# A change to a kernel

A Trainium2 kernel in raw Bass. Each change is traced through the code before it is run; then its result is given, and at the end why.

## The inputs

From the reference program:

~~~python
kernel_name = 'mk_macaron_d1_jaxref_r8_23a6ed'
~~~

The reference program's inputs, by name, type and shape:

~~~text
L0_attn_x: float32 [8, 1024, 128]
L0_attn_ln_scale: float32 [128]
L0_attn_ln_bias: float32 [128]
L0_attn_W_hidden: float32 [128, 512]
L0_attn_b_hidden: float32 [512]
L0_attn_W_qk: float32 [128, 128]
L0_attn_b_qk: float32 [128]
L0_attn_os_weight: float32 [2, 128]
L0_attn_os_bias: float32 [2, 128]
L0_attn_W_out: float32 [256, 128]
L0_attn_b_out: float32 [128]
L0_ffn_gate_w: float32 [8, 128]
L0_ffn_gate_b: float32 [8]
L0_ffn_w1: float32 [8, 128, 176]
L0_ffn_b1: float32 [8, 176]
L0_ffn_w3: float32 [8, 128, 176]
L0_ffn_b3: float32 [8, 176]
L0_ffn_w2: float32 [8, 176, 128]
L0_ffn_b2: float32 [8, 128]
L0_ffn_sw1: float32 [128, 176]
L0_ffn_sb1: float32 [176]
L0_ffn_sw3: float32 [128, 176]
L0_ffn_sb3: float32 [176]
L0_ffn_sw2: float32 [176, 128]
L0_ffn_sb2: float32 [128]
~~~

## The kernel

This version passes the check below. Parts that the changes do not touch are left out, as marked.

~~~python
from contextlib import ExitStack
import numpy as np
import concourse.bass as bass
from concourse import mybir
F32 = mybir.dt.float32
F32R = mybir.dt.float32r
I32 = mybir.dt.int32
ALU = mybir.AluOpType
ACT = mybir.ActivationFunctionType
AX = mybir.AxisListType
B, N, D = 8, 1024, 128
E, H, HID = 8, 176, 256
P = 128
HALF = N // 2
TT = HALF // P
NR = E * H // P
NBL = -(-(E + 1) * H // P)
# ... lines 18 to 24 stand in the diff
TINY = 2.0 ** -120
C_B1, C_B3 = 0, NBL
C_SB2 = 2 * NBL
C_LNS, C_LNB, C_BQK, C_BG = C_SB2 + 1, C_SB2 + 2, C_SB2 + 3, C_SB2 + 4
C_QW, C_KW, C_QB, C_KB = C_BG + 2, C_BG + 3, C_BG + 4, C_BG + 5
# ... lines 30 to 44 left out
def reach(eng, sem, count):
    if count.turn is None:
        if count.first > 0:
            eng.wait_ge(sem, count.first)
    else:
        assert count.first > 0
        eng.wait_ge(sem, count.turn * count.step + count.first)
class Chunk:
    def __init__(self, q, r, b, half, ffn):
        self.q, self.r, self.b, self.half, self.ffn = q, r, b, half, ffn
class Norm:
    def __init__(self, u, i, kind, source, b, half, r=None, q=None):
        self.u, self.i, self.kind, self.source, self.b, self.half, self.r, self.q = u, i, kind, source, b, half, r, q
# ... lines 58 to 63 stand in the diff
    second = Norm(Count(1), Count(1), "ffn", "xin", Count(0), 1, Count(1), Count(0))
    att = Norm(Count(2), Count(2), "att", "xa", Count(0), 0)
    following = Norm(Count(3), Count(4), "ffn", "xin", Count(1), 0, Count(2), Count(1))
    return c, first, second, att, following
def phases_of_turn(turn):
    q, u, i = Count(2, 4, turn), Count(4, 5, turn), Count(5, 6, turn)
    b, last = Count(1, 1, turn), Count(0, 1, turn)
    c = [Chunk(q + k, q + k, b if k < 2 else last, k % 2, 1 if k < 2 else 2) for k in range(4)]
    preps = [
        Norm(u, i, "ffn", "xin", b, 1, q + 1, q),
        Norm(u + 1, i + 1, "ffn", "xb", last, 0, q + 2, q + 1),
        Norm(u + 2, i + 2, "ffn", "xb", last, 1, q + 3, q + 2),
        Norm(u + 3, i + 3, "att", "xa", b, 0),
    ]
    following = Norm(u + 4, i + 5, "ffn", "xin", b + 1, 0, q + 4, q + 3)
    return c, preps, b, following
def phases_after():
# ... lines 81 to 83 left out
    second = Norm(Count(u + 1), Count(i + 1), "ffn", "xb", b, 1, Count(q + 2), Count(q))
    first.table, second.table = c[0].q, c[1].q
    return c, first, second
def build(nc, x, cols, consts, sel, w1, w3, w2, wsmall, b2, bv, out):
    with ExitStack() as ctx:
        def sb(name, shape, dt=F32):
            return ctx.enter_context(nc.sbuf_tensor(name, shape, dt))
        def sem(name):
            return ctx.enter_context(nc.semaphore(name))
        ring = [ctx.enter_context(nc.psum_tensor(f"ring{k}", [P, HALF], F32)) for k in range(4)]
        rwb = ctx.enter_context(nc.psum_tensor("rwb", [P, HALF], F32))
        y = ctx.enter_context(nc.psum_tensor("y", [P, HALF], F32))
        tn = ctx.enter_context(nc.psum_tensor("tn", [P, HALF], F32))
        tp = ctx.enter_context(nc.psum_tensor("tp", [P, HALF], F32))
        w1_h, w1_l = sb("w1_h", [P, HW], F32R), sb("w1_l", [P, HW], F32R)
        w3_h, w3_l = sb("w3_h", [P, HW], F32R), sb("w3_l", [P, HW], F32R)
        w2_h, w2_l = sb("w2_h", [P, HW], F32R), sb("w2_l", [P, HW], F32R)
        WS = 2 * HID + D + 2 * D + E
        ws_h, ws_l = sb("ws_h", [P, WS], F32R), sb("ws_l", [P, WS], F32R)
        O_QK, O_OUT, O_GW = 2 * HID, 2 * HID + D, 2 * HID + 3 * D
# ... lines 104 to 106 left out
        bv_f = sb("bv_f", [2, HID])
        bv_h, bv_lo = sb("bv_h", [2, HID], F32R), sb("bv_lo", [2, HID], F32R)
# ... lines 109 to 112 left out
        ident, before = const[:, 0:P], const[:, P:P + E * E]
        ones_f = const[0:2, P + E * E:]
        xin, xa, xb = sb("xin", [P, KT * D]), sb("xa", [P, KT * D]), sb("xb", [P, KT * D])
        res = sb("res", [P, KT * D])
        st, mv = sb("st", [P, KT, 6]), sb("mv", [P, KT, 2])
        vv, ri, t1, t2 = sb("vv", [P, KT]), sb("ri", [P, KT], I32), sb("t1", [P, KT]), sb("t2", [P, KT])
# ... lines 119 to 121 left out
        mx, sm, rc = sb("mx", [P, TT]), sb("sm", [P, TT]), sb("rc", [P, TT])
        lg, sl, dn, ex, sc, bi = (sb(k, [P, TT, E]) for k in ("lg", "sl", "dn", "ex", "sc", "bi"))
        diff = sb("diff", [P, TT, E * E])
        gt, eq = sb("gt", [P, TT, E * E]), sb("eq", [P, TT, E * E])
        rank, rw = sb("rank", [P, TT, E]), sb("rw", [P, TT, E])
        rwh = sb("rwh", [P, TT, E], F32R)
        rw3 = sb("rw3", [P, TT, P])
# ... lines 129 to 132 left out
        p_h = [sb(f"p_h{k}", [P, HALF], F32R) for k in range(4)]
        p_l = [sb(f"p_l{k}", [P, HALF], F32R) for k in range(4)]
        ys = sb("ys", [P, HALF])
        axf = sb("axf", [P, HALF])
        ax_h, ax_l = sb("ax_h", [P, N], F32R), sb("ax_l", [P, N], F32R)
        scratch = sb("scratch", [P, 5 * N])
        qkf, kqt = scratch[:, 0:N], scratch[:, N:2 * N]
        vf, gate = scratch[:, 2 * N:3 * N], scratch[:, 3 * N:5 * N]
        k_h, k_l = sb("k_h", [P, N], F32R), sb("k_l", [P, N], F32R)
        q_h, q_l = sb("q_h", [P, N], F32R), sb("q_l", [P, N], F32R)
        v_h, v_l = sb("v_h", [P, KT * HID], F32R), sb("v_l", [P, KT * HID], F32R)
        o_f, o_h, o_l = sb("o_f", [P, N]), sb("o_h", [P, N], F32R), sb("o_l", [P, N], F32R)
# ... lines 145 to 156 left out
        w3_done, w1_done, rwb_done, w2_done = sem("w3_done"), sem("w1_done"), sem("rwb_done"), sem("w2_done")
# ... lines 158 to 161 left out
        item_done, item_read = sem("item_done"), sem("item_read")
        kqf_done, kq_hi, kq_lo = sem("kqf_done"), sem("kq_hi"), sem("kq_lo")
        vh_done, vl_done = sem("vh_done"), sem("vl_done")
        a_done, ah_done, al_done, av_done = sem("a_done"), sem("ah_done"), sem("al_done"), sem("av_done")
# ... lines 166 to 169 left out
        def half(t, h):
            return t[:, h * HALF:(h + 1) * HALF]
        def tile(t, k):
            return t[:, k * P:(k + 1) * P]
# ... lines 174 to 176 left out
        acc = [y, tp]
# ... lines 178 to 180 left out
        def _(sp):
# ... lines 182 to 187 left out
            for h in range(2):
                sp.dma_start(half(res, h)[0:2 * E, :], half(sel, h)).then_inc(stored[h], 16)
            sp.dma_start(xa[0:2 * E, 0:E * H - N], sel[:, N:]).then_inc(w_loaded[6], 16)
# ... lines 191 to 200 left out
            def turn(t, batch, following):
                reach(sp, x1_done, Count(4, 4, t))
                sp.dma_start(xin[:], x_dram[following]).then_inc(x_loaded, 16)
                for h in range(2):
                    reach(sp, x1_done, Count(5 + h, 4, t))
                    sp.dma_start(half(out_dram[batch], h), half(res, h)).then_inc(stored[h], 16)
            with sp.Fori(0, B - 2) as t:
                turn(t, t, t + 2)
            last = 4 * (B - 2)
            sp.wait_ge(x1_done, last + 4)
            sp.dma_start(xin[:], x_dram[0]).then_inc(x_loaded, 16)
            for h in range(2):
                sp.wait_ge(x1_done, last + 5 + h)
                sp.dma_start(half(out_dram[B - 2], h), half(res, h)).then_inc(stored[h], 16)
            for h in range(2):
                sp.wait_ge(x1_done, 4 * B - 1 + h)
                sp.dma_start(half(out_dram[B - 1], h), half(res, h)).then_inc(stored[h], 16)
# ... lines 218 to 221 left out
        def _(pe):
            mm = nc.tensor.matmul
            def product(out, a_h, a_l, b_h, b_l, start=True, stop=True):
                mm(out, a_h, b_h, start=start, stop=False)
                mm(out, a_l, b_h, start=False, stop=False)
                return mm(out, a_h, b_l, start=False, stop=stop)
            def turn_x(n, h=0):
# ... lines 229 to 233 left out
                elif n.before_kind == "att":
                    reach(pe, axf_done, n.before)
                for k in range(TT):
                    last = nc.tensor.transpose(tile(tn, k), tile(xn, k), ident)
                last.then_inc(xt_done, 1)
            def logits(n):
                reach(pe, xl_done, n.r + 1)
                xh, xl = xt_h[n.r.mod(2)], xt_l[n.r.mod(2)]
                for k in range(TT):
                    last = product(tn[:, k * E:(k + 1) * E], tile(xh, k), tile(xl, k),
                                   ws_h[:, O_GW:O_GW + E], ws_l[:, O_GW:O_GW + E])
                last.then_inc(lg_done, 1)
            def turn_route(n):
                reach(pe, table_step, n.table * TABLE_STEPS + TABLE_STEPS)
                for k in range(TT):
                    last = nc.tensor.transpose(tile(tn, k), rw3[:, k, :], ident)
                last.then_inc(rt_done, 1)
            def down(ch, j):
# ... lines 252 to 256 left out
                product(y[:], tile(w2_h, j), tile(w2_l, j), p_h[n.mod(4)][:], p_l[n.mod(4)][:],
                        start=False, stop=(j == NBL - 1)).then_inc(w2_done, 1)
            def turn_y(ch):
                reach(pe, ys_done, ch.q + 1)
                reach(pe, x1_done, ch.q)
                for k in range(TT):
                    last = nc.tensor.transpose(tile(tp, k), tile(ys, k), ident)
# ... lines 264 to 274 stand in the diff
                if h == 0 and j % 2 == 0:
                    reach(pe, vl_done, b * TT + j // 2 + 1)
                reach(pe, al_done, b * (2 * KT) + m + 1)
                for k in range(2):
# ... lines 279 to 285 stand in the diff
                for k in range(2):
                    reach(pe, o_split, b * 4 + 2 * h + k + 1)
                    w = slice(O_OUT + k * D, O_OUT + (k + 1) * D)
                    last = product(zbank[h][:], ws_h[:, w], ws_l[:, w], half(o_h, k), half(o_l, k),
                                   start=(k == 0), stop=(k == 1))
                last.then_inc(z_done, 1)
            def turn_z(b, h):
                reach(pe, zs_done, b * 2 + h + 1)
# ... lines 294 to 313 stand in the diff
                        if j == 1 and before == "att":
                            reach(pe, x2_done, att_b * 2 + 1)
# ... lines 316 to 322 stand in the diff
                        if j == LAG and before == "att":
                            reach(pe, og_read, att_b * 4 + 3)
                        down(ch, j - LAG)
                    elif pending and before == "ffn":
                        down(ch.before, NBL - LAG + j)
                    elif pending and before == "att":
                        values(att_b, 2 * KT - LAG + j)
                    if j == 0:
                        turn_route(ch.norm)
                    if pending and before == "ffn" and j == 3:
                        turn_y(ch.before)
                    if pending and before == "att" and j == 8:
                        project(att_b, 1)
                    if pending and before == "att" and j == 10:
                        turn_z(att_b, 1)
                    if prep and j == (5 if prep.kind == "ffn" else 6):
                        turn_x(prep)
                    if prep and prep.kind == "att" and j == 8:
                        turn_x(prep, 1)
                    if prep and prep.kind == "ffn" and j == 7:
# ... lines 343 to 347 left out
            def attention(b, last_chunk, pending, prep):
                q = last_chunk.q
                for h in range(2):
# ... lines 351 to 353 left out
                    product(ring[h][:], ws_h[:, O_QK:O_QK + D], ws_l[:, O_QK:O_QK + D],
                            half(ax_h, h), half(ax_l, h)).then_inc(item_done, 1)
                if pending:
                    down(last_chunk, NBL - 3)
                reach(pe, g_done, q * NBL + NBL)
                for k in range(TT):
# ... lines 360 to 366 stand in the diff
                        mm(o, tile(ax_h, xs), ws_l[:, 0:HID], start=False, stop=False)
                        last = mm(o, ones[:], bv_h[:], start=False, stop=True)
                    last.then_inc(item_done, 1)
                    if pending and k == 1:
# ... lines 371 to 385 stand in the diff
                        reach(pe, x1_done, q + 1)
                    if m >= LAG:
                        values(b, m - LAG)
                    if m == 3:
                        turn_x(prep)
# ... lines 391 to 396 left out
            def attention_rest(b):
                for m in range(2 * KT - LAG, 2 * KT):
# ... lines 399 to 408 left out
        def _(act):
            act_fn = nc.scalar.activation
            def copy_x(n, h=0):
                reach(act, xt_done, n.i + h + 1)
                if n.kind == "ffn":
                    reach(act, w1_done, n.q * NBL)
                    act_fn(xt_h[n.r.mod(2)][:], tn[:], ACT.Copy).then_inc(xh_done, 1)
                else:
                    reach(act, axl_done, n.b * 2 + h)
                    act_fn(axf[:], tn[:], ACT.Identity, bias=c(C_LNB), scale=c(C_LNS)).then_inc(axf_done, 1)
            def silu_logits(n):
                reach(act, route_step, n.r * ROUTE_STEPS + 2)
                act_fn(sl[:], lg[:], ACT.Silu).then_inc(sl_done, 1)
            def copy_route(n):
                reach(act, rt_done, n.table + 1)
                reach(act, w2_done, n.q * NBL)
                act_fn(rwt[n.r.mod(2)][:], tn[0:3 * E, :], ACT.Copy).then_inc(rt_copied, 1)
            def up(ch, j, before):
# ... lines 427 to 433 stand in the diff
                    .then_inc(u_done, 1)
            def silu(ch, j):
                n = ch.q * NBL + j
                reach(act, g_done, n + 1)
                if j < NR:
                    act_fn(g[n.mod(4)][:], g[n.mod(4)][:], ACT.Silu).then_inc(s_done, 1)
                else:
                    reach(act, lo_done, n - 1)
                    act_fn(p[n.mod(2)][:], g[n.mod(4)][:], ACT.Silu).then_inc(s_done, 1)
            def high(ch, j, before=None):
                n = ch.q * NBL + j
                if j < NR:
                    reach(act, p_done, ch.q * NR + j + 1)
# ... lines 447 to 453 stand in the diff
            def half_y(ch):
# ... lines 455 to 461 stand in the diff
                    if prep and prep.kind == "ffn" and j == 9:
                        silu_logits(prep)
                    if j >= 1:
                        silu(ch, j - 1)
                    elif pending and before == "ffn":
                        silu(ch.before, NBL - 1)
                    up(ch, j, before)
                    if prep and j == (6 if prep.kind == "ffn" else 7):
                        copy_x(prep)
                    if prep and prep.kind == "att" and j == 9:
                        copy_x(prep, 1)
                    if j >= 1:
                        high(ch, j - 1, before)
                    elif pending and before == "ffn":
                        high(ch.before, NBL - 1)
                    if j == 0:
                        copy_route(ch.norm)
                    if pending and before == "att" and j == 9:
                        bias_z(ch.att_b, 1)
# ... lines 481 to 484 left out
            def bias_z(b, h):
                reach(act, z_done, b * 2 + h + 1)
                if h == 0:
                    reach(act, yt_done, ys_uses_before(b))
                else:
                    reach(act, zt_done, b * 2 + 1)
# ... lines 491 to 497 stand in the diff
                elif k < 2 + TT:
# ... lines 499 to 515 stand in the diff
                item(b, 0)
                if pending:
                    high(last_chunk, NBL - 1)
# ... lines 519 to 532 stand in the diff
                        silu_logits(prep)
                    if m == 15:
                        bias_z(b, 0)
            def start():
                for dst, src, k in ((ws_h[:], xb[:, 0:WS], 2), (w3_h[:], stage[1], 3), (w1_h[:], stage[0], 4),
                                    (w2_h[:], stage[2], 5)):
                    act.wait_ge(w_loaded[k], 16)
                    act_fn(dst, src, ACT.Copy).then_inc(copies_done, 1)
# ... lines 541 to 548 left out
        def _(dve):
# ... lines 550 to 552 left out
            def norm(n, part):
                at = n.u * NORM_STEPS
                src = sources(n)
                tiles = TT * len(n.halves)
                if n.kind == "ffn":
                    src = half(src, n.half)
                if part == 0:
                    reach(dve, norm_step, at)
                    if n.source == "xin" and n.half == 0:
# ... lines 562 to 564 left out
                    if n.source == "xb":
                        reach(dve, x2_done, n.b * 2 + n.half + 1)
                    for k in range(TT):
                        last = v.bn_stats(st[:, k, :], tile(src, k))
                    if n.kind == "ffn":
                        last.then_inc(norm_step, 1)
                elif part == "second":
                    for k in range(TT, tiles):
                        last = v.bn_stats(st[:, k, :], tile(src, k))
                    last.then_inc(norm_step, 1)
                elif part == 1:
# ... lines 576 to 578 left out
                    for k in range(tiles):
                        last = v.bn_aggr(mv[:, k, :], st[:, k, :])
                    last.then_inc(norm_step, 1)
                elif part == 2:
                    reach(dve, norm_step, at + 2)
                    one, two = (1.0, EPS) if n.kind == "ffn" else (1.0 + EPS, EPS * EPS)
                    v.tensor_scalar(vv[:, 0:tiles], mv[:, 0:tiles, 1], one, two, ALU.mult, ALU.add).then_inc(norm_step, 1)
# ... lines 586 to 589 left out
                    v.tensor_scalar(ri[:, 0:tiles], ri[:, 0:tiles], -1.0, float(0x5F3759DF), ALU.mult, ALU.add)\
                        .then_inc(norm_step, 1)
                elif part <= 5:
                    k = at + 5 + 3 * (part - 3)
                    r, t1_, t2_ = ri[:, 0:tiles].bitcast(F32), t1[:, 0:tiles], t2[:, 0:tiles]
                    reach(dve, norm_step, k)
                    v.scalar_tensor_tensor(t1_, r, -0.5, r, ALU.mult, ALU.mult).then_inc(norm_step, 1)
                    reach(dve, norm_step, k + 1)
                    v.tensor_tensor(t2_, t1_, vv[:, 0:tiles], ALU.mult).then_inc(norm_step, 1)
                    reach(dve, norm_step, k + 2)
                    v.scalar_tensor_tensor(r, t2_, 1.5, r, ALU.add, ALU.mult).then_inc(norm_step, 1)
                else:
                    h = part - 6
                    reach(dve, norm_step, at + NORM_STEPS)
                    reach(dve, xt_done, n.i + h)
                    for k in range(TT):
                        t = h * TT + k
                        last = v.tensor_scalar(tile(xn, k), tile(src, t), mv[:, t, 0:1],
                                               ri[:, t:t + 1].bitcast(F32), ALU.subtract, ALU.mult)
                    last.then_inc(xn_ready, 1)
            def low_x(n):
                reach(dve, xh_done, n.r + 1)
                k = n.r.mod(2)
                v.tensor_tensor(xt_l[k][:], tn[:], xt_h[k][:].bitcast(F32), ALU.subtract).then_inc(xl_done, 1)
            def high_ax(n, h):
                reach(dve, axf_done, n.b * 2 + h + 1)
                v.tensor_copy(half(ax_h, h), axf[:]).then_inc(axh_done, 1)
            def wide(t):
                return t[:].unsqueeze(2).to_broadcast([P, TT, E])
            def route(n, part):
                at = n.r * ROUTE_STEPS
                if part == 0:
                    l3 = tn[:, 0:TT * E].rearrange("p (t e) -> p t e", e=E)
# ... lines 623 to 626 left out
                    v.tensor_tensor(lg[:], l3, wide(mx), ALU.subtract).then_inc(route_step, 1)
                elif part == 1:
                    reach(dve, sl_done, n.r + 1)
                    v.scalar_tensor_tensor(dn[:], lg[:], TINY, sl[:], ALU.subtract, ALU.subtract)\
# ... lines 631 to 634 left out
                    v.scalar_tensor_tensor(ex[:], sl[:], TINY, dn[:], ALU.subtract, ALU.mult)\
                        .then_inc(route_step, 1)
                elif part == 2:
# ... lines 638 to 642 left out
                    v.tensor_tensor(sc[:], ex[:], wide(rc), ALU.mult).then_inc(route_step, 1)
                    reach(dve, route_step, at + 8)
                    gb = col[:, C_GB:C_GB + E].unsqueeze(1).to_broadcast([P, TT, E])
                    v.tensor_tensor(bi[:], sc[:], gb, ALU.add).then_inc(route_step, 1)
                elif part == 3:
                    mine = bi[:].unsqueeze(3).to_broadcast([P, TT, E, E])
                    other = bi[:].unsqueeze(2).to_broadcast([P, TT, E, E])
                    first = before.unsqueeze(1).to_broadcast([P, TT, E * E])
                    reach(dve, route_step, at + 9)
                    v.tensor_tensor(diff[:].rearrange("p t (e f) -> p t e f", f=E), other, mine, ALU.subtract)\
                        .then_inc(route_step, 1)
                    reach(dve, route_step, at + 10)
                    v.scalar_tensor_tensor(eq[:], diff[:], 0.0, first, ALU.is_equal, ALU.mult)\
                        .then_inc(route_step, 1)
                elif part == 4:
# ... lines 658 to 662 left out
                elif part == 5:
# ... lines 664 to 666 left out
                    v.scalar_tensor_tensor(rw[:], rank[:], 2.0, sc[:], ALU.is_lt, ALU.mult).then_inc(table_step, 1)
                    reach(dve, table_step, made + 1)
                    v.tensor_copy(rwh[:], rw[:]).then_inc(table_step, 1)
                else:
                    reach(dve, table_step, n.table * TABLE_STEPS + 2)
                    reach(dve, rt_done, n.table)
                    high = rwh[:].bitcast(F32).unsqueeze(2).to_broadcast([P, TT, 2, E])
                    v.tensor_copy(rw3[:, :, 0:4 * E].rearrange("p t (k e) -> p t k e", e=2 * E)[:, :, :, 0:E], high)\
                        .then_inc(table_step, 1)
                    v.tensor_tensor(rw3[:, :, E:2 * E], rw[:], rwh[:].bitcast(F32), ALU.subtract)\
                        .then_inc(table_step, 1)
            def product(ch, j, before):
                n = ch.q * NBL + j
# ... lines 680 to 686 stand in the diff
                    reach(dve, p_done, done)
                v.scalar_tensor_tensor(g[n.mod(4)][:], ring[2 * n.mod(2) + 1][:], c(C_B1 + j), u[n.mod(2)][:],
                                       ALU.add, ALU.mult).then_inc(g_done, 1)
            def weigh(ch, j):
                n = ch.q * NBL + j
# ... lines 692 to 694 left out
                v.tensor_tensor(p[n.mod(2)][:], g[n.mod(4)][:], rwb[:], ALU.mult).then_inc(p_done, 1)
            def residual(ch):
                reach(dve, yt_done, ch.q + 1)
                src, dst = (xin, xa) if ch.ffn == 1 else (xb, res)
                if ch.ffn == 2:
                    reach(dve, stored[ch.half], ch.b * 16 + 16)
                else:
                    reach(dve, x2_done, ch.b * 2 + ch.half - 1)
# ... lines 703 to 709 stand in the diff
            def split_o(b, h, part):
                if part == 0:
                    reach(dve, og_read, b * 4 + 2 * h + 2)
                    reach(dve, z_done, b * 2 + h)
                    v.tensor_copy(o_h[:], o_f[:]).then_inc(oh_done, 1)
                else:
                    reach(dve, oh_done, b * 2 + h + 1)
                    for k in range(2):
                        v.tensor_tensor(half(o_l, k), half(o_f, k), half(o_h, k).bitcast(F32), ALU.subtract)\
                            .then_inc(o_split, 1)
            def residual_z(b, h):
# ... lines 721 to 730 stand in the diff
                    if 1 <= j <= NR:
                        weigh(ch, j - 1)
                    if prep and prep.kind == "ffn" and j == 12:
                        route(prep, 4)
                    product(ch, j, before)
# ... lines 736 to 743 stand in the diff
                            split_o(ch.att_b, 1, 0)
                        if j == 11:
                            residual_z(ch.att_b, 1)
                    if prep and prep.kind == "ffn":
                        for part in {0: (0,), 1: (1, 2), 2: (3,), 3: (4, 5), 4: (6,)}.get(j, ()):
                            norm(prep, part)
                        if j == 6:
                            low_x(prep)
                        if 8 <= j < 12:
                            route(prep, j - 8)
                        if j == 12:
# ... lines 755 to 764 stand in the diff
                w, bb = (C_KW, C_KB) if k % 2 == 0 else (C_QW, C_QB)
                v.tensor_scalar(half(kqt, k % 2), half(qkf, k // 2), c(w), c(bb), ALU.mult, ALU.add)\
                    .then_inc(kqf_done, 1)
                reach(dve, kqf_done, b * 4 + k + 1)
                v.tensor_copy(half((k_h, q_h)[k % 2], k // 2), half(kqt, k % 2)).then_inc(kq_hi, 1)
            def split_v(b, k):
                cut = slice(k * HALF, (k + 1) * HALF)
                reach(dve, item_read, b * RING + 2 + k + 1)
                v.tensor_copy(v_h[:, cut], half(vf, k % 2)).then_inc(vh_done, 1)
                reach(dve, vh_done, b * TT + k + 1)
# ... lines 775 to 820 stand in the diff
                gate_o(b, 1, 1)
                split_o(b, 1, 0)
                residual_z(b, 1)
            def prepare(n):
                for k in range(7):
                    norm(n, k)
                low_x(n)
                for k in range(7):
                    route(n, k)
            def prepare_att(n):
                for k in (0, "second", 1, 2, 3, 4, 5, 6, 7):
                    norm(n, k)
                    if k == 6:
                        high_ax(n, 0)
                high_ax(n, 1)
            def start():
                dve.wait_ge(w_loaded[1], 16)
                v.tensor_scalar(hb2[:], c(C_SB2), 0.5, None, ALU.mult).then_inc(split_done, 1)
# ... lines 839 to 846 left out
                v.tensor_tensor(b2_lo[:], b2_f[:], b2_h[:].bitcast(F32), ALU.subtract).then_inc(split_done, 1)
                v.tensor_tensor(bv_lo[:], bv_f[:], bv_h[:].bitcast(F32), ALU.subtract).then_inc(split_done, 1)
# ... lines 849 to 851 left out
                v.tensor_copy(sel_sb[:, 0:N], res[0:2 * E, 0:N])
                v.tensor_copy(sel_sb[:, N:], xa[0:2 * E, 0:E * H - N]).then_inc(split_done, 1)
                for k, (dst, src, hi) in enumerate(((ws_l[:], xb[:, 0:WS], ws_h), (w3_l[:], stage[1], w3_h),
                                                    (w1_l[:], stage[0], w1_h), (w2_l[:], stage[2], w2_h))):
                    dve.wait_ge(copies_done, k + 1)
                    v.tensor_tensor(dst, src, hi[:].bitcast(F32), ALU.subtract).then_inc(split_done, 1)
# ... lines 858 to 860 left out
        def _(pool):
            gp = nc.gpsimd
            def low(ch, j):
                n = ch.q * NBL + j
                reach(pool, hi_done, n + 1)
                gp.tensor_tensor(p_l[n.mod(4)][:], p[n.mod(2)][:], p_h[n.mod(4)][:].bitcast(F32),
                                 ALU.subtract).then_inc(lo_done, 1)
            def low_ax(n, h):
# ... lines 869 to 882 stand in the diff
                low(ch, NBL - 1)
            def low_o(b, h, k):
                reach(pool, oh_done, b * 2 + h + 1)
                gp.tensor_tensor(half(o_l, k), half(o_f, k), half(o_h, k).bitcast(F32), ALU.subtract)\
                    .then_inc(o_split, 1)
            def low_kq(b, k):
                reach(pool, kq_hi, b * 4 + k + 1)
                hi, lo = ((k_h, k_l), (q_h, q_l))[k % 2]
                gp.tensor_tensor(half(lo, k // 2), half(kqt, k % 2), half(hi, k // 2).bitcast(F32),
# ... lines 892 to 908 stand in the diff
            link_chunks_and_run(pool, ffn, ffn_rest, attention, attention_rest,
                                prepare=lambda n: None, prepare_att=lambda n: (low_ax(n, 0), low_ax(n, 1)),
                                start=lambda: pool.wait_ge(w_loaded[0], 16))
SPLITS = 11
# ... lines 913 to 916 left out
def link_chunks_and_run(eng, ffn, ffn_rest, attention, attention_rest, prepare, prepare_att, start):
    def follow(n, before_kind, before):
        n.before_kind, n.before = before_kind, before
        return n
    start()
    c, first, second, att, following = phases_before()
    c[1].before = c[0]
    follow(first, None, None)
    follow(second, "ffn", Count(1))
    follow(att, "ffn", Count(2))
    follow(following, "att", Count(2))
    att.q_of_source = Count(1)
    c[0].norm, c[1].norm = first, second
    prepare(first)
    ffn(c[0], None, False, second)
    ffn(c[1], "ffn", True, None)
    ffn_rest(c[1])
    prepare_att(att)
    attention(Count(0), c[1], False, following)
    with eng.Fori(0, B - 1) as turn:
        c, preps, b, following = phases_of_turn(turn)
        for k in range(1, 4):
            c[k].before = c[k - 1]
        c[0].att_b = b - 1
        for k in range(4):
            follow(preps[k], "ffn", c[k].r + 1)
            c[k].norm = preps[k - 1]
        c[0].norm = Norm(None, None, "ffn", "xin", b, 0, c[0].r, c[0].q - 1)
        c[0].norm.after_att = True
        follow(following, "att", b * 2 + 2)
# ... lines 947 to 953 stand in the diff
    c[1].before = c[0]
    follow(first, "ffn", c[0].q)
    follow(second, "ffn", c[1].q)
    attention_rest(Count(B - 1))
    c[0].norm, c[1].norm = first, second
    prepare(first)
    ffn(c[0], "att", False, second)
    ffn(c[1], "ffn", True, None)
    ffn_rest(c[1])
def kernel(L0_attn_x, L0_attn_ln_scale, L0_attn_ln_bias, L0_attn_W_hidden, L0_attn_b_hidden, L0_attn_W_qk,
# ... lines 964 to 982 left out
    one_cols = [L0_ffn_sb2, L0_attn_ln_scale, L0_attn_ln_bias, L0_attn_b_qk, bh[HID:HID + P], bh[HID + P:],
# ... lines 984 to 987 left out
    before = np.tril(np.ones((E, E), np.float32), -1).reshape(1, E * E)
# ... lines 989 to 993 left out
    arrays = {
        "x": arr(L0_attn_x), "cols": arr(cols), "consts": arr(consts), "sel": arr(sel),
        "w1": arr(wide(L0_ffn_w1, L0_ffn_sw1)), "w3": arr(wide(L0_ffn_w3, L0_ffn_sw3)), "w2": arr(down),
        "wsmall": arr(wsmall), "b2": arr(L0_ffn_b2), "bv": arr(bh[:HID].reshape(1, HID)),
    }
    nc = bacc.Bacc("TRN2", target_bir_lowering=False, num_devices=1)
    args = [nc.dram_tensor(k, a.shape, mybir.dt.from_np(a.dtype), kind="ExternalInput").ap()
            for k, a in arrays.items()]
    out = nc.dram_tensor("out", (B, N, D), F32, kind="ExternalOutput").ap()
# ... lines 1003 to 1005 left out
~~~

## The check

Each version is built for the chip and then run in the instruction-level simulator with its race detector on. The run must end, and the outputs must be finite and agree with the reference within bounds. A version can fail by a data race, a semaphore race, a deadlock, NaN or inf, wrong values, a read of memory that it has not written, or a refusal by the build. The simulator fills memory that was never written with NaN and refuses most reads of bytes that still belong to an earlier tile.

## Change 1, to the kernel above

~~~diff
--- before.py
+++ after.py
@@ -18,7 +18,7 @@
 HW = NBL * P
 KT = N // P
 RING = 2 + TT + 4 + 2 * KT
-SIM0 = RING - 2 * KT
+SIM0 = 2 + TT
 LAG = 3
 NORM_STEPS, ROUTE_STEPS, TABLE_STEPS = 14, 13, 4
 EPS = 1e-5
@@ -58,6 +58,14 @@
         self.table = r
         self.after_att = False
         self.halves = (half,) if kind == "ffn" else (0, 1)
+def score_item(m):
+    return SIM0 + m + min(m, 4)
+def gate_item(k):
+    return SIM0 + 2 * k + 1
+def bank_of(item):
+    return (item if item < SIM0 else item + 2) % 4
+def read_before(item):
+    return item - 3 if item < SIM0 or item >= SIM0 + 2 else item - 1
 def phases_before():
     c = [Chunk(Count(k), Count(k), Count(0), k, 1) for k in range(2)]
     first = Norm(Count(0), Count(0), "ffn", "xin", Count(0), 0, Count(0), Count(-1))
@@ -264,11 +272,18 @@
                 last.then_inc(yt_done, 1)
             def scores(b, m):
                 h, j = divmod(m, KT)
-                item = SIM0 + m
+                item = score_item(m)
                 if m in (0, KT // 2, KT):
                     reach(pe, kq_lo, b * 4 + {0: 2, KT // 2: 3, KT: 4}[m])
-                reach(pe, item_read, b * RING + item - 3)
-                product(ring[item % 4][:], tile(k_h, j), tile(k_l, j), half(q_h, h), half(q_l, h))\
+                reach(pe, item_read, b * RING + read_before(item))
+                product(ring[bank_of(item)][:], tile(k_h, j), tile(k_l, j), half(q_h, h), half(q_l, h))\
+                    .then_inc(item_done, 1)
+            def gate_product(b, k):
+                hb, h = divmod(k, 2)
+                item = gate_item(k)
+                reach(pe, item_read, b * RING + read_before(item))
+                w = slice(HID + hb * P, HID + (hb + 1) * P)
+                product(ring[bank_of(item)][:], ws_h[:, w], ws_l[:, w], half(ax_h, h), half(ax_l, h))\
                     .then_inc(item_done, 1)
             def values(b, m):
                 h, j = divmod(m, KT)
@@ -279,7 +294,7 @@
                     if m == KT:
                         reach(pe, og_read, b * 4 + k + 1)
                     cut = slice(j * HID + k * P, j * HID + (k + 1) * P)
-                    last = product(acc[k][:], v_h[:, cut], v_l[:, cut], p_h[m % 4][:], p_l[m % 4][:],
+                    last = product(acc[k][:], v_h[:, cut], v_l[:, cut], p_h[(m + 1) % 4][:], p_l[(m + 1) % 4][:],
                                    start=(j == 0), stop=(j == KT - 1))
                 last.then_inc(av_done, 1)
             def project(b, h):
@@ -294,20 +309,22 @@
                 for k in range(TT):
                     last = nc.tensor.transpose(tile(zbank[h], k), tile(ys, k), ident)
                 last.then_inc(zt_done, 1)
-            def ffn(ch, before, pending, prep):
+            def ffn(ch, before, pending, prep, following=None):
                 xh, xl = xt_h[ch.r.mod(2)], xt_l[ch.r.mod(2)]
                 att_b = None if before != "att" else ch.att_b
                 reach(pe, xl_done, ch.r + 1)
                 for j in range(NBL):
                     n = ch.q * NBL + j
                     if j < 2 and before == "att":
-                        reach(pe, item_read, att_b * RING + RING)
+                        reach(pe, item_read, att_b * RING + RING - 2 + 2 * j)
                     elif j < 2 and before is None:
                         pass
                     else:
                         reach(pe, g_done, n - 1)
                     pair = 2 * n.mod(2)
                     product(ring[pair][:], tile(w3_h, j), tile(w3_l, j), xh[:], xl[:]).then_inc(w3_done, 1)
+                    if j == 1:
+                        product(ring[pair + 1][:], tile(w1_h, j), tile(w1_l, j), xh[:], xl[:]).then_inc(w1_done, 1)
                     if 1 <= j <= NR:
                         if j == 1:
                             reach(pe, rt_copied, ch.q + 1)
@@ -316,7 +333,8 @@
                         reach(pe, p_done, ch.q * NR + j - 1)
                         mm(rwb[:], tile(sel_sb, j - 1), rwt[ch.r.mod(2)][0:2 * E, :],
                            start=True, stop=True).then_inc(rwb_done, 1)
-                    product(ring[pair + 1][:], tile(w1_h, j), tile(w1_l, j), xh[:], xl[:]).then_inc(w1_done, 1)
+                    if j != 1:
+                        product(ring[pair + 1][:], tile(w1_h, j), tile(w1_l, j), xh[:], xl[:]).then_inc(w1_done, 1)
                     if j >= LAG:
                         if j == LAG and before == "ffn":
                             reach(pe, ys_done, ch.q)
@@ -360,7 +378,7 @@
                     item = 2 + k
                     reach(pe, item_read, b * RING + item - 3) if item >= 4 else None
                     for t in range(2):
-                        o = ring[item % 4][:, t * HID:(t + 1) * HID]
+                        o = ring[bank_of(item)][:, t * HID:(t + 1) * HID]
                         xs = 2 * k + t
                         mm(o, tile(ax_h, xs), ws_h[:, 0:HID], start=True, stop=False)
                         mm(o, tile(ax_l, xs), ws_h[:, 0:HID], start=False, stop=False)
@@ -371,15 +389,10 @@
                         down(last_chunk, NBL - 2)
                     if pending and k == 3:
                         down(last_chunk, NBL - 1)
-                for k in range(4):
-                    item = 2 + TT + k
-                    hb, h = divmod(k, 2)
-                    reach(pe, item_read, b * RING + item - 3)
-                    w = slice(HID + hb * P, HID + (hb + 1) * P)
-                    product(ring[item % 4][:], ws_h[:, w], ws_l[:, w], half(ax_h, h), half(ax_l, h))\
-                        .then_inc(item_done, 1)
                 for m in range(2 * KT):
                     scores(b, m)
+                    if m < 4:
+                        gate_product(b, m)
                     if pending and m == 0:
                         turn_y(last_chunk)
                     if m == LAG:
@@ -427,7 +440,7 @@
                 n = ch.q * NBL + j
                 reach(act, w3_done, n + 1)
                 if j < 2 and before == "att":
-                    reach(act, a_done, ch.att_b * (2 * KT) + 2 * KT)
+                    reach(act, a_done, ch.att_b * (2 * KT) + 2 * KT - 1 + j)
                 else:
                     reach(act, g_done, n - 1)
                 act_fn(u[n.mod(2)][:], ring[2 * n.mod(2)][:], ACT.Identity, bias=c(C_B3 + j))\
@@ -447,7 +460,7 @@
                 else:
                     reach(act, s_done, n + 1)
                 if j < 4 and before == "att":
-                    reach(act, av_done, ch.att_b * (2 * KT) + 2 * KT)
+                    reach(act, av_done, ch.att_b * (2 * KT) + min(2 * KT - 2 + j, 2 * KT))
                 else:
                     reach(act, w2_done, n - 3)
                 act_fn(p_h[n.mod(4)][:], p[n.mod(2)][:], ACT.Copy).then_inc(hi_done, 1)
@@ -455,7 +468,7 @@
                 reach(act, w2_done, ch.q * NBL + NBL)
                 reach(act, yt_done, ch.q)
                 act_fn(ys[:], y[:], ACT.Identity, bias=hb2[:, 0:1], scale=0.5).then_inc(ys_done, 1)
-            def ffn(ch, before, pending, prep):
+            def ffn(ch, before, pending, prep, following=None):
                 for j in range(NBL):
                     if pending and before == "ffn" and j == 3:
                         half_y(ch.before)
@@ -491,7 +504,7 @@
                 act_fn(ys[:], zbank[h][:], ACT.Identity, bias=c(C_BO)).then_inc(zs_done, 1)
             def item(b, k):
                 reach(act, item_done, b * RING + k + 1)
-                bank = ring[k % 4]
+                bank = ring[bank_of(k)]
                 if k < 2:
                     reach(act, kqf_done, b * 4)
                     act_fn(half(qkf, k), bank[:], ACT.Silu, bias=c(C_BQK)).then_inc(item_read, 1)
@@ -499,17 +512,17 @@
                     reach(act, vl_done, b * TT + k - 2 - 1)
                     act_fn(half(vf, k % 2), bank[:], ACT.Silu).then_inc(item_read, 1)
                 else:
-                    kk = k - 2 - TT
+                    kk = (k - SIM0) // 2
                     reach(act, og_read, b * 4)
                     act_fn(gate[:, kk * HALF:(kk + 1) * HALF], bank[:], ACT.Silu,
                            bias=c(C_BG + kk // 2)).then_inc(item_read, 1)
             def relu(b, m):
-                reach(act, item_done, b * RING + SIM0 + m + 1)
+                reach(act, item_done, b * RING + score_item(m) + 1)
                 if m < 2:
                     reach(act, g_done, after_ffn(b))
                 else:
                     reach(act, a_done, b * (2 * KT) + m - 1)
-                act_fn(u[m % 2][:], ring[(SIM0 + m) % 4][:], ACT.Relu, scale=1.0 / N).then_inc(item_read, 1)
+                act_fn(u[m % 2][:], ring[bank_of(score_item(m))][:], ACT.Relu, scale=1.0 / N).then_inc(item_read, 1)
             def attention(b, last_chunk, pending, prep):
                 if pending:
                     silu(last_chunk, NBL - 1)
@@ -519,14 +532,12 @@
                 item(b, 1)
                 for k in range(2, 2 + TT):
                     item(b, k)
-                item(b, 2 + TT)
-                item(b, 3 + TT)
                 if pending:
                     half_y(last_chunk)
-                for k in range(4 + TT, SIM0):
-                    item(b, k)
                 for m in range(2 * KT):
                     relu(b, m)
+                    if m < 4:
+                        item(b, gate_item(m))
                     if m == 3:
                         copy_x(prep)
                     if m == 7:
@@ -680,7 +691,7 @@
                 reach(dve, w1_done, n + 1)
                 reach(dve, u_done, n + 1)
                 if j < 4 and before == "att":
-                    reach(dve, al_done, ch.att_b * (2 * KT) + 2 * KT)
+                    reach(dve, al_done, ch.att_b * (2 * KT) + min(2 * KT - 2 + j, 2 * KT))
                 else:
                     reach(dve, s_done, n - 3)
                     done = ch.q * NR + max(j - 3, 0)
@@ -703,7 +714,7 @@
                 v.tensor_tensor(half(dst, ch.half), half(src, ch.half), tp[:], ALU.add).then_inc(x1_done, 1)
             def gate_o(b, h, part):
                 reach(dve, av_done, b * (2 * KT) + (h + 1) * KT)
-                reach(dve, item_read, b * RING + SIM0)
+                reach(dve, item_read, b * RING + gate_item(3) + 1)
                 reach(dve, o_split, b * 4 + 2 * h)
                 v.tensor_tensor(half(o_f, part), acc[part][:],
                                 gate[:, (2 * part + h) * HALF:(2 * part + h + 1) * HALF], ALU.mult).then_inc(og_read, 1)
@@ -721,10 +732,12 @@
                 reach(dve, zt_done, b * 2 + h + 1)
                 reach(dve, x1_done, b * 4 + h + 1)
                 v.tensor_tensor(half(xb, h), half(xa, h), zbank[h][:], ALU.add).then_inc(x2_done, 1)
-            def ffn(ch, before, pending, prep):
+            def ffn(ch, before, pending, prep, following=None):
                 for j in range(NBL):
                     if j == 0 and ch.norm.after_att:
                         route(ch.norm, 5)
+                        if pending:
+                            residual_z(ch.att_b, 0)
                         route(ch.norm, 6)
                     if pending and before == "att" and j == 3:
                         gate_o(ch.att_b, 1, 0)
@@ -736,8 +749,6 @@
                     if pending and before == "ffn" and j == 5:
                         residual(ch.before)
                     if pending and before == "att":
-                        if j == 0:
-                            residual_z(ch.att_b, 0)
                         if j == 3:
                             gate_o(ch.att_b, 1, 1)
                         if j == 5:
@@ -755,10 +766,12 @@
                             route(prep, 5)
                             route(prep, 6)
                     if prep and prep.kind == "att":
-                        for part in {0: (0,), 1: ("second",), 2: (1, 2), 3: (3,), 4: (4, 5), 5: (6,), 7: (7,)}.get(j, ()):
+                        for part in {0: (0,), 1: ("second",), 2: (1, 2), 3: (3, 4), 4: (5,), 5: (6,), 7: (7,)}.get(j, ()):
                             norm(prep, part)
-                        if j in (7, 9):
-                            high_ax(prep, (j - 7) // 2)
+                        if j in (8, 10):
+                            high_ax(prep, (j - 8) // 2)
+                        for part in {10: (0,), 11: (1, 2), 12: (3, 4, 5)}.get(j, ()):
+                            norm(following, part)
             def kq(b, k):
                 reach(dve, item_read, b * RING + k // 2 + 1)
                 reach(dve, kq_lo, b * 4 + k - 1)
@@ -775,46 +788,46 @@
                 v.tensor_tensor(v_l[:, cut], half(vf, k % 2), v_h[:, cut].bitcast(F32), ALU.subtract)\
                     .then_inc(vl_done, 1)
             def square(b, m):
-                reach(dve, item_read, b * RING + SIM0 + m + 1)
+                reach(dve, item_read, b * RING + score_item(m) + 1)
                 if m == 0:
                     reach(dve, s_done, after_ffn(b))
                     reach(dve, w2_done, after_ffn(b))
                     reach(dve, p_done, b * (4 * NR) + 2 * NR)
                 if m >= 4:
                     reach(dve, al_done, b * (2 * KT) + m - 3)
-                v.tensor_tensor(g[m % 4][:], u[m % 2][:], u[m % 2][:], ALU.mult).then_inc(a_done, 1)
+                v.tensor_tensor(g[(m + 1) % 4][:], u[m % 2][:], u[m % 2][:], ALU.mult).then_inc(a_done, 1)
                 reach(dve, a_done, b * (2 * KT) + m + 1)
                 if m >= 4:
                     reach(dve, av_done, b * (2 * KT) + m - 3)
-                v.tensor_copy(p_h[m % 4][:], g[m % 4][:]).then_inc(ah_done, 1)
+                v.tensor_copy(p_h[(m + 1) % 4][:], g[(m + 1) % 4][:]).then_inc(ah_done, 1)
             def attention(b, last_chunk, pending, prep):
+                if not pending:
+                    for part in range(6):
+                        norm(prep, part)
                 kq(b, 0)
                 kq(b, 1)
-                split_v(b, 0)
-                split_v(b, 1)
+                for k in range(TT):
+                    split_v(b, k)
                 kq(b, 2)
-                norm(prep, 0)
-                split_v(b, 2)
-                norm(prep, 1)
-                kq(b, 3)
-                norm(prep, 2)
-                split_v(b, 3)
-                norm(prep, 3)
                 for m in range(2 * KT):
-                    if m == 11:
+                    if m == 10:
                         gate_o(b, 0, 0)
                         gate_o(b, 0, 1)
                     square(b, m)
-                    if m < 3:
-                        norm(prep, m + 4)
+                    if m == 2:
+                        norm(prep, 6)
+                    if m == 3:
+                        kq(b, 3)
                     if pending and m == 1:
                         residual(last_chunk)
                     if m == 4:
                         low_x(prep)
-                    if 6 <= m <= 10:
+                    if 6 <= m <= 9:
                         route(prep, m - 6)
-                    if m in (12, 13):
-                        split_o(b, 0, m - 12)
+                    if m in (11, 12):
+                        split_o(b, 0, m - 11)
+                    if m == 13:
+                        route(prep, 4)
             def attention_rest(b):
                 residual_z(b, 0)
                 gate_o(b, 1, 0)
@@ -869,14 +882,14 @@
                 reach(pool, axh_done, n.b * 2 + h + 1)
                 gp.tensor_tensor(half(ax_l, h), axf[:], half(ax_h, h).bitcast(F32), ALU.subtract)\
                     .then_inc(axl_done, 1)
-            def ffn(ch, before, pending, prep):
+            def ffn(ch, before, pending, prep, following=None):
                 for j in range(NBL):
                     if j >= 1:
                         low(ch, j - 1)
                     elif pending and before == "ffn":
                         low(ch.before, NBL - 1)
-                    if prep and prep.kind == "att" and j in (8, 10):
-                        low_ax(prep, (j - 8) // 2)
+                    if prep and prep.kind == "att" and j in (9, 11):
+                        low_ax(prep, (j - 9) // 2)
                     if pending and before == "att" and j in (5, 6):
                         low_o(ch.att_b, 1, j - 5)
             def ffn_rest(ch):
@@ -892,17 +905,18 @@
                                  ALU.subtract).then_inc(kq_lo, 1)
             def low_a(b, m):
                 reach(pool, ah_done, b * (2 * KT) + m + 1)
-                gp.tensor_tensor(p_l[m % 4][:], g[m % 4][:], p_h[m % 4][:].bitcast(F32), ALU.subtract)\
-                    .then_inc(al_done, 1)
+                k = (m + 1) % 4
+                gp.tensor_tensor(p_l[k][:], g[k][:], p_h[k][:].bitcast(F32), ALU.subtract).then_inc(al_done, 1)
             def attention(b, last_chunk, pending, prep):
                 low_kq(b, 0)
                 if pending:
                     low(last_chunk, NBL - 1)
                 low_kq(b, 1)
                 low_kq(b, 2)
-                low_kq(b, 3)
                 for m in range(2 * KT):
                     low_a(b, m)
+                    if m == 3:
+                        low_kq(b, 3)
             def attention_rest(b):
                 low_o(b, 1, 0)
                 low_o(b, 1, 1)
@@ -947,7 +961,7 @@
         preps[3].q_of_source = c[1].q
         ffn(c[0], "att", True, preps[0])
         for k in range(1, 4):
-            ffn(c[k], "ffn", True, preps[k])
+            ffn(c[k], "ffn", True, preps[k], following)
         attention(b, c[3], True, following)
     c, first, second = phases_after()
     c[0].att_b = Count(B - 1)
~~~

### Trace

1. The hunks in order.
 - Constants: `SIM0` goes from 10 to 6. New `score_item`, `gate_item`, `bank_of`, `read_before` map items to ring banks.
 - PE: `scores` uses the new numbers. `gate_product` is added and the gate block removed. `values` reads `p_h/p_l[(m + 1) % 4]`. In `ffn`, the j<2 wait after attention is `RING - 2 + 2 * j`, and the w1 product of j=1 moves ahead of the rwb matmul.
 - ACT: `up` waits a_done 15+j, `high` waits av_done min(14+j, 16), and `item`/`relu` use the new banks with gates interleaved.
 - DVE: `product` waits al_done min(14+j, 16), and `gate_o` waits item_read 14. `residual_z(…, 0)` moves between route 5 and 6. The att norm parts move, `high_ax` goes to j=8 and 10, and norm parts 0-5 of `following` go to j=10-12. `square` uses slot (m+1)%4, and the attention order changes.
 - Pool: `low_ax` goes from j=8, 10 to j=9, 11. `low_a` uses slot (m+1)%4, and `low_kq(b, 3)` follows `low_a(b, 3)`.
 - Linking: `ffn` receives `following`.

2. Do the item numbers stay unique? NBL=13, TT=4, KT=8, RING=26. Scores m=0..4 are items 6, 8, 10, 12, 14; m=15 is 25. Gates are 7, 9, 11, 13. PE and ACT both walk score, gate, score, gate, then scores alone, so item_done and item_read keep one order and reach 26.

3. Is a ring bank overwritten early? Items 0-5 take banks 0,1,2,3,0,1; items 6, 7, 8, 9 take 0,1,2,3. Item 6 replaces item 4 and waits item_read 5; item 7 replaces item 5 and waits 6. Item 8 replaces item 2 and waits 5; item 10 replaces item 6 and waits 7. The last item, 25, is bank 3, replacing 21, and waits 22. Each wait covers the predecessor's read.

4. Do the relaxed waits into the FFN hold? After attention q = 2+4t, so n = 26+52t at j=0: even, and 2 mod 4. j=0 writes rings 0 and 1, last used by items 22 and 23, and waits 24. j=1 writes rings 2 and 3 and waits 26. `up` at j=0 writes u[0], last read by square 14, under a_done 15. For g and p_h, j=0 uses slot 2, last used by m=13 ((13+1)%4=2), under counts of 14. j=1 uses slot 3 (m=14) under 15, and j=2 uses slot 0 (m=15) under 16. The first chunk after the loop has q=30, 390 mod 4 = 2, the same slots. These close on the counts.

5. Are gate columns kept? `kk = (k - SIM0) // 2` gives 0..3 for items 7, 9, 11, 13, and `gate_product` k uses hb, h = divmod(k, 2). `gate_o` reads 2*part+h after item_read 14, which includes item 13. The match holds.

6. Can attention stall on the moved `kq(b, 3)` or `gate_o`? Scores m=8 wait kq_lo 4. DVE issues kq 3 after square 3, and Pool issues low_kq 3 after low_a 3; neither needs m=8. `gate_o` before square 10 needs av_done 8, from `values(b, 7)` on PE at m=10. That needs `low_a(b, 7)`, while scores 10 need only relu 6. No cycle is there.

7. Does the early `following` norm clobber the att norm? Att part 7 reads mv and ri at j=7, and `following` starts at j=10 on VectorE. Its u is one higher, so it waits for the 14 completed steps, which end with part 5; a wait that covers part 7's reads would have to be in omitted lines. The x load waits x1_done 4+4t, which the residual of c[1] supplies during c[2]. The exact x_loaded wait is in omitted lines; the producer is already released.

8. The Pool shift needs the att preparation in c[3] traced across engines. ACT order per j is printed: `silu(ch, j - 1)`, `up(ch, j, before)`, at j == 9 `copy_x(prep, 1)`, and only then `high(ch, j - 1, before)`. `copy_x` for att has `reach(act, axl_done, n.b * 2 + h)`. In the first Fori turn n.b = 1, so h=1 needs axl_done 3.

9. Who supplies the third axl_done? Batch 0's `prepare_att` on Pool gives 2. The next is `low_ax(prep, 0)`, now issued when `j in (9, 11)`, after `low(ch, j - 1)` of that same trip, which is `low(ch, 8)`.

10. What does `low(ch, 8)` wait on? `reach(pool, hi_done, n + 1)` with n = q*13+8. In this chunk q=5, so n=73 and hi_done must reach 74. That increment is on the ACT copy in `high(ch, 8)`, issued at ACT j=9 behind `copy_x(prep, 1)`. ACT's instruction stream is ordered (the Trainium skill's PSUM page calls the ScalarE queue strict FIFO), so `high(ch, 8)` cannot pass the blocked copy. Pool's stream likewise cannot send `low_ax` ahead of `low(ch, 8)`.

11. Does another increment break this ring? hi_done comes once per `high`. After `high(ch, 7)` at ACT j=8 it stands at 73, one short. axl_done comes only from `low_ax`, and it stands at 2. Under the old placement, Pool at j=8 ran `low(ch, 7)`, needing 73, then `low_ax(prep, 0)`, which released ACT at j=9. The shift to 9 removes that slack. DVE's `high_ax(prep, 0)` at j=8 can supply axh_done, but Pool never reaches the instruction that would use it.

12. The moved `residual_z(…, 0)` waits zt_done from `turn_z(b, 0)`, whose PE call lies in omitted lines, so nothing is charged to it. The final chunk skips it because its norm lacks `after_att`.

13. The ring banks, slots and counts close. The waits between ACT and Pool in c[3] of the first turn form a closed ring: ACT `copy_x(prep, 1)` needs axl_done 3, Pool `low_ax(prep, 0)` sits behind `low(ch, 8)`, and that needs ACT's `high(ch, 8)`. It is met on every schedule before any batch is stored, and no wrong value or race was found ahead of it. The forecast is a hang.

Verdict before the run: it deadlocks (chance of passing: 3 in 100).

### Result

The version deadlocked.

~~~text
DeadlockException: Deadlock detected!
simulate(): machine quiescent with 21 timeline(s) still parked — deadlock:
  Core 0: ACT waits for PL, PL waits for ACT.
  The program has branches, so an instruction said to be still to come may never run.
  Core 0: ACT is stuck at I-3609 (Activation, kernel.py:431): axl_done (Sem142) is 2 and must be >= 3. PL I-6944 (Tenso
~~~

## Trying a fix

Steps 8 to 10 found this fault: Sem142 is `axl_done`, 2 against 3, at `copy_x(prep, 1)`. The message is cut inside Pool's I-6944. `low_ax(prep, 0)` must return to trip 8; `low_ax(prep, 1)` can stay at 11.

~~~diff
--- before.py
+++ after.py
@@ -889,6 +889,6 @@
                     elif pending and before == "ffn":
                         low(ch.before, NBL - 1)
-                    if prep and prep.kind == "att" and j in (9, 11):
-                        low_ax(prep, (j - 9) // 2)
+                    if prep and prep.kind == "att" and j in (8, 11):
+                        low_ax(prep, (j - 8) // 2)
                     if pending and before == "att" and j in (5, 6):
                         low_o(ch.att_b, 1, j - 5)
~~~

Pool now needs only `high(ch, 7)` before `low_ax(prep, 0)`, and VectorE's `high_ax(prep, 0)` in trip 8 needs nothing of ACT's trip 9. At 11, `(11 - 8) // 2` gives 1, and `low(ch, 10)` precedes it. No buffer or count is added. The remaining risk is a hidden second fault, chiefly the moved `residual_z` or the early `following` norm, whose left-out waits likely hold. Chance of passing: 83 in 100.

The patched version passed the check.

The run confirms the cause: with `low_ax(prep, 0)` back in trip 8 the version passed; it was not run on a chip. The patch cures the fault. It takes back the first Pool shift and keeps the second. The try's "must return to trip 8" is too strong: for this ring only the place ahead of `low(ch, 8)` matters on Pool, and by the printed lines moving `copy_x(prep, 1)` behind `high(ch, 8)` on ACT would also open this ring; that was not run. The try's "likely hold" guesses at left-out lines.

## Why change 1 failed

The deciding rule comes from the code: each engine meets its waits in program order, so a call that frees another engine may not stand behind a wait that only that engine's later work can meet. Before the change the call stood behind `low(ch, 7)`, whose wait ACT meets with `high(ch, 7)`, one trip before the copy. A chip would hang too, since the Trainium skill's page on debugging hangs lists unsatisfiable semaphore waits as a cause; not run.

The trace in hindsight. The forecast was right, and steps 8 to 10 decided it. Their counts recount correctly, and the message confirms the ACT side and the pair of engines. The ring banks, slots and counts of steps 2 to 5 also recount correctly. Step 7 left the x_loaded wait to omitted lines, and step 12 left the place of `turn_z(b, 0)` to them. The patched version keeps both arrangements, so the simulator raised no fault there; that settles nothing about a chip.

To carry over. When a producer call moves later in its engine's stream, list the waits it now stands behind, and check whether any of them can be met, directly or through another engine, only by work that the consumer's engine issues after the consumer.
